# A change to a kernel

A Trainium2 kernel in raw Bass. Each change is traced through the code before it is run; then its result is given, and at the end why.

## The inputs

From the reference program:

~~~python
kernel_name = 'mk_flamingo_gated_d2_seqx_r8_10b4d6'
~~~

The reference program's inputs, by name, type and shape:

~~~text
x: float32 [4, 256, 256]
ctx_1024: float32 [4, 1601, 128]
mask_BxS2_bf1: bool [4, 1601]
g_xattn: float32 [2]
g_ffn: float32 [2]
L0_xattn_Wq: float32 [256, 256]
L0_xattn_bq: float32 [256]
L0_xattn_Wk: float32 [128, 256]
L0_xattn_bk: float32 [256]
L0_xattn_Wv: float32 [128, 256]
L0_xattn_bv: float32 [256]
L0_xattn_Wkv_dca: float32 [128, 512]
L0_xattn_bkv_dca: float32 [512]
L0_xattn_qn_w: float32 [16]
L0_xattn_qn_b: float32 [16]
L0_xattn_kn_w: float32 [16]
L0_xattn_kn_b: float32 [16]
L0_xattn_kn_dca_w: float32 [16]
L0_xattn_kn_dca_b: float32 [16]
L0_xattn_Wo: float32 [256, 256]
L0_xattn_bo: float32 [256]
L0_ffn_sw1: float32 [128, 256]
L0_ffn_swg: float32 [128, 256]
L0_ffn_sw2: float32 [256, 128]
L0_ffn_rw1: float32 [16, 128, 64]
L0_ffn_rwg: float32 [16, 128, 64]
L0_ffn_rw2: float32 [16, 64, 128]
L0_ffn_Wg: float32 [16, 256]
L0_ffn_Wdown: float32 [64, 256]
L0_ffn_Wup: float32 [256, 64]
L0_ffn_biases: float32 [16]
L1_xattn_Wq: float32 [256, 2048]
L1_xattn_Wk: float32 [128, 1024]
L1_xattn_Wv: float32 [128, 1024]
L1_xattn_Wo: float32 [2048, 256]
L1_ffn_W_up: float32 [1024, 256]
L1_ffn_W_gate: float32 [1024, 256]
L1_ffn_W_down: float32 [256, 1024]
~~~

## The kernel

This version passes the check below. Parts that the changes do not touch are left out, as marked.

~~~python
from contextlib import ExitStack
import concourse.bass as bass
from concourse import mybir
F32 = mybir.dt.float32
BF16 = mybir.dt.bfloat16
U8 = mybir.dt.uint8
ALU = mybir.AluOpType
ACT = mybir.ActivationFunctionType
AX = mybir.AxisListType
B, S, D, KD = 4, 256, 256, 128
PR0 = [1, 1, 1, 2]
FOLD0 = 4
WST = 2
LEAD = 17
S2, NDCA = 1601, 16
NMAIN = S2 - NDCA
NKT = 13
TAIL = S2 - 12 * 128
TMAIN = NMAIN - 12 * 128
H = 16
NT = B * S // 128
E = 16
SCALE1 = 1.0 / float(128.0 ** 0.5)
NEG = 1e30
INS = ["x", "ctxT", "ctxk", "mrow", "mcol", "mtail", "gates", "wk0", "wv0", "wo0", "bo0", "prm",
       "sw1T", "swgT", "sw2T", "rw1T", "rwgT", "rw2T", "WgT", "WdT", "WuT", "bias_e",
       "wqT1", "wkT1", "wvT1", "wo1", "wup", "wgate", "wdown", "ident", "seld", "rsel"]
class Lane:
    def __init__(self, eng, sem):
        self.eng, self.sem, self.n, self.seen = eng, sem, 0, {}
    def wait(self, *after):
        for t in after:
            if t is None:
                continue
            if isinstance(t, list):
                self.wait(*t)
                continue
            sem, v = t
            if self.seen.get(id(sem), 0) < v:
                self.seen[id(sem)] = v
                self.eng.wait_ge(sem, v)
    def do(self, f, *after, sig=True):
        self.wait(*after)
        ins = f()
        if not sig:
            return None
        self.n += 1
        ins.then_inc(self.sem, 1)
        return (self.sem, self.n)
    def last(self):
        return (self.sem, self.n) if self.n else None
def program(nc, a, out):
    root = ExitStack()
    with root:
        def sem(name):
            return root.enter_context(nc.semaphore(name))
        engines = (("pe", nc.tensor), ("dve", nc.vector), ("act", nc.scalar), ("pool", nc.gpsimd), ("sp", nc.sync))
        pe, dve, act, pool, sp = (Lane(e, sem("s_" + n)) for n, e in engines)
        V, T, A, G = nc.vector, nc.tensor, nc.scalar, nc.gpsimd
        nd = [0]
        arena = root.enter_context(nc.sbuf_tensor("arena", [128, 207 * 256], F32))
        class Region:
            def __init__(self, lo, hi=207 * 1024):
                self.at, self.hi = lo, hi
        keep = Region(0)
        def sb(name, shape, dt=F32, region=keep):
            n = 1
            for v in shape[1:]:
                n *= v
            size = (n * {F32: 4, BF16: 2, U8: 1}[dt] + 63) // 64 * 64
            lo = region.at
            region.at += size
            assert region.at <= region.hi, (name, region.at, region.hi)
            t_ = arena[0:shape[0], lo // 4:(lo + size) // 4]
            if dt != F32:
                t_ = t_.bitcast(dt)
            t_ = t_[:, 0:n]
            if len(shape) > 2:
                ax = "abcde"[:len(shape) - 1]
                t_ = t_.rearrange(f"p ({' '.join(ax)}) -> p {' '.join(ax)}", **dict(zip(ax, shape[1:])))
            return t_
        def load(dst, src, *after, lane=None):
            nd[0] += 1
            s = sem(f"d{nd[0]}")
            lane = lane or sp
            lane.wait(*after)
            eng = nc.sync if lane is sp else nc.gpsimd
            eng.dma_start(dst, src).then_inc(s, 16)
            return (s, 16)
        class Counted:
            def __init__(self, name):
                self.s, self.n = sem(name), 0
            def start(self, dst, src, *after):
                sp.wait(*after)
                self.n += 16
                nc.sync.dma_start(dst, src).then_inc(self.s, 16)
                return (self.s, self.n)
        def mm(out_, lhsT, rhs, *after, start=True, stop=True, sig=True):
            return pe.do(lambda: T.matmul(out_, lhsT, rhs, start=start, stop=stop, skip_group_check=True),
                         *after, sig=sig)
        def tp(out_, in_, idn, *after, sig=True):
            return pe.do(lambda: T.transpose(out_, in_, idn), *after, sig=sig)
        def barrier():
            ts = [l.last() for l in (pe, dve, act, pool)]
            for l in (pe, dve, act, pool, sp):
                l.wait(ts)
        BK = [root.enter_context(nc.psum_tensor(f"BK{i}", [128, 512], F32)) for i in range(8)]
        BANKS = [b_[:, :] for b_ in BK]
        MB = [BK[4], BK[5]]
        MI = BK[7]
        MBf = [None, None]
        x_sb = sb("x_sb", [128, NT, D])
        idn = sb("idn", [128, 128])
# ... lines 114 to 125 left out
        def ln_batch(b, hold, key, done):
            sl = slice(2 * b, 2 * b + 2)
            t = None
            for i in (2 * b, 2 * b + 1):
                t1 = dve.do(lambda: V.bn_stats(bns[:, i, :], x_sb[:, i, :]), x_tok[i], xnf[0])
                t = dve.do(lambda: V.bn_aggr(mv[:, i, :], bns[:, i, :]), t1)
            t = act.do(lambda: A.activation(rsq[:, sl], mv[:, sl, 1], ACT.Sqrt, bias=cst[:, 0:1]), t, t_c0)
            yield
            tr = dve.do(lambda: V.reciprocal(rst[:, sl], rsq[:, sl]), t)
            for k, i in enumerate((2 * b, 2 * b + 1)):
                t = dve.do(lambda: V.tensor_scalar(xn[:, k, :], x_sb[:, i, :], mv[:, i, 0:1], rst[:, i:i + 1],
                                                   ALU.subtract, ALU.mult), tr, xnf[0])
            yield
            for k in range(2):
                for c in range(2):
                    j = 2 * c + k
                    t1 = tp(BK[7][:, 128 * j:128 * j + 128], xn[:, k, 128 * c:128 * c + 128], idn[:, :], t, hold[key],
                            t_id, sig=(k + c == 2))
            xnf[0] = t1
            hold[key] = done[b] = act.do(lambda: A.copy(xnT[:, :, 256 * b:256 * b + 256],
                                                        BK[7][:, :].rearrange("p (c n) -> p c n", c=2)), t1)
            yield
        KB = 1024
# ... lines 149 to 164 left out
        Q = sb("Q", [128, 2, 8, 512], BF16, L0b)
# ... lines 166 to 173 left out
        NP = 6
# ... lines 175 to 180 left out
        on = sb("on", [128, 16, 16], F32, L0a)
# ... lines 182 to 202 left out
        for lo, hi in ((0, 2), (2, 7)):
            wk3 = wk[:, lo:hi, :].rearrange("p a (h d) -> p (a h) d", d=16)
            ws = wsum[:, 16 * lo:16 * hi]
            t = dve.do(lambda: V.tensor_reduce(ws, wk3, AX.X, ALU.add), t_wk)
            t_wkc.append(dve.do(lambda: V.scalar_tensor_tensor(
                out=wk3, in0=ws.unsqueeze(2).to_broadcast([128, 16 * (hi - lo), 16]), scalar=-1.0 / 16, in1=wk3,
                op0=ALU.mult, op1=ALU.add), t))
        t_rsb = act.do(lambda: A.copy(rsb[:, :, :, :].rearrange("p a b n -> p (a b) n"), rsf), t_rs)
        t_va = []
        for i in range(2):
            t_va.append(pool.do(lambda: G.memset(va[:, i, 0:12, :, 16:17], 1.0)))
            t = pool.do(lambda: G.memset(va[:, i, 12, :, :], 0.0))
            t_va.append(pool.do(lambda: G.memset(va[0:TMAIN, i, 12, :, 16:17], 1.0), t))
        t_q0 = pool.do(lambda: G.memset(Q[:, :, :, :], 0.0))
        t_ss = pool.do(lambda: G.memset(ss[:, :, :], 16.0))
        t_pv0 = dve.do(lambda: V.memset(BK[6][:, :], 0.0))
        t_vone = []
        for i in range(2):
            t_vone.append(dve.do(lambda: V.tensor_scalar(vd[0:TAIL, i, :, 16:17], va[0:TAIL, i, 0, :, 16:17],
                                                         prm[0:TAIL, 8:9], None, ALU.mult), t_va, t_prm))
        lnx = {}
        def grp(ap):
            return ap.rearrange("p (h d) -> p h d", d=16)
        fr = {"bank": {7: None}, "X": [None, None], "xi": 0, "bi": 0, "sq": [t_rsb, t_rsb], "si": 0, "kt": None, "qt": None,
              "kc": None, "kcq": None, "ss": t_ss, "kst": [None, None], "va": [None, None], "Q": [None, None],
              "ctx": [None, None], "PV": t_pv0}
        ktok, qtok, vtok, rowtok0 = {}, {}, {}, {}
        def prep(b, banks):
# ... lines 231 to 233 left out
            def bank():
                i = banks[fr["bi"] % len(banks)]
                fr["bi"] += 1
                return i, BK[i], fr["bank"].get(i)
            def stats(lo, hi, n, t):
                k = fr["si"] % 2
                fr["si"] += 1
                s4 = sq[0:n, 4 * k:4 * k + hi - lo, :]
                t1 = act.do(lambda: A.activation(s4, kc[0:n, lo:hi, :], ACT.Square), t, fr["sq"][k])
                yield
                if b == 0:
                    fr["sq"][k] = dve.do(lambda: V.tensor_reduce(
                        ss[0:n, lo:hi, :], s4.rearrange("p k (h d) -> p k h d", d=16), AX.X, ALU.add), t1, fr["ss"])
                    return fr["sq"][k]
                sv = s4.rearrange("p k (h d) -> p (k h) d", d=16)
                for w in (8, 4, 2):
                    t1 = pool.do(lambda: G.tensor_tensor(sv[:, :, 0:w], sv[:, :, 0:w], sv[:, :, w:2 * w], ALU.add), t1)
                fr["sq"][k] = pool.do(lambda: G.tensor_tensor(
                    ss[0:n, lo:hi, :].rearrange("p k h -> p (k h)").unsqueeze(2), sv[:, :, 0:1], sv[:, :, 1:2], ALU.add),
                    t1, fr["ss"])
                return fr["sq"][k]
            def queries():
                yield from ln_batch(b, fr["bank"], 7, lnx)
                for t2 in range(2):
                    i, bk, bf_ = bank()
                    tok = b * S + t2 * 128
                    mm(bk[:, 0:256], xnT[:, 0, tok:tok + 128], wk[:, 2, :], bf_, lnx[b], t_wkc[1], start=True, stop=False, sig=False)
                    t = mm(bk[:, 0:256], xnT[:, 1, tok:tok + 128], wk[:, 3, :], start=False, stop=True)
                    fr["bank"][i] = t = dve.do(lambda: V.tensor_tensor(kc[:, 14 + t2, :], bk[:, 0:256], wk[:, 6, :],
                                                                       ALU.add), t, fr["kcq"])
                    tq0.append(t)
                    yield
            st, tq0 = [], []
# ... lines 267 to 307 left out
            def scaled(lo, hi, n):
                v = kc[0:n, lo:hi, :].rearrange("p k (h d) -> p (k h) d", d=16)
                eng, ob = (pool, G) if b else (dve, V)
                return eng.do(lambda: ob.tensor_tensor(
                    v, v, ss[0:n, lo:hi, :].rearrange("p k h -> p (k h)").unsqueeze(2)
                    .to_broadcast([n, (hi - lo) * 16, 16]), ALU.mult), t_r)
# ... lines 314 to 317 left out
            def scale_out(bk, i, fill, n, wcol):
                k = fr["xi"] % 2
                fr["xi"] += 1
                fr["bank"][i] = tx = act.do(lambda: A.activation(
                    Xt[:, k, 0:n], bk, ACT.Identity, scale=prm[:, wcol:wcol + 1], bias=prm[:, wcol + 1:wcol + 2]), fill,
                    t_prm, fr["X"][k])
                return k, n, tx
            def split(x_, hi, lo, after):
                k, n, tx = x_
                th = dve.do(lambda: V.tensor_copy(hi, Xt[:, k, 0:n]), tx, after)
                eng, ob = (pool, G) if n > 100 and b else (dve, V)
                fr["X"][k] = eng.do(lambda: ob.tensor_tensor(lo, Xt[:, k, 0:n], hi, ALU.subtract), th)
                return fr["X"][k]
# ... lines 331 to 401 left out
        rowd = [nc.dram_tensor(f"rowd{i}", (16, 128), BF16, kind="Internal").ap() for i in range(2)]
# ... lines 403 to 493 left out
        def out0(b, qd, tpv):
            fr["PV"] = t = act.do(lambda: A.copy(oT[:, :], BK[6][:, :]), tpv, oTf[0])
            yield
            MI_ = BK[7]
# ... lines 498 to 532 left out
            yield
        def chain(*gens):
            for g in gens:
                if g is not None:
                    yield from g
# ... lines 538 to 579 left out
        def router_parts(l_rw):
            old = [pe.last(), act.last(), dve.last()]
            t_rh = pool.do(lambda: G.tensor_copy(rwh[:, :, :], rwf[:, :, :]), *l_rw, old)
            return t_rh, pool.do(lambda: G.tensor_tensor(rwl[:, :, :], rwf[:, :, :], rwh[:, :, :], ALU.subtract), t_rh)
        preps = {0: prep(0, [0, 1, 2, 3, 7])}
        def need(b, p):
            while (b, p) not in ktok:
                next(preps[b])
        LAG0 = 2
        NS0 = 16 * NKT
        mxs = chain(*[max0(g // 4, g % 4, need) for g in range(16)])
        og, nmx, ln0 = iter(()), [0], {}
        def maxima(half):
            while nmx[0] * 26 < (2 * (s_ + LEAD) + half) * 29:
                next(mxs, None)
                nmx[0] += 1
        for s_ in range(-LEAD, NS0 + LAG0):
            kt = s_ % 13
            b, qd = s_ // 52, (s_ // 13) % 4
            if s_ >= 0 and s_ < NS0:
                while (b, qd) not in rowtok0:
                    next(mxs)
                    nmx[0] += 1
                if kt == 0 and qd == 0:
                    for _ in preps[b]:
                        pass
                    if b == B - 1:
                        lf = moe_loads(fr["kst"][0], fr["ctx"][0])
# ... lines 608 to 611 left out
                for _ in range(PR0[s_ % 4]):
                    if b + 1 < B:
                        next(preps[b + 1], None)
            elif s_ < 0:
                next(preps[0], None)
                next(preps[0], None)
            maxima(1)
            if LAG0 <= s_:
                t = value0(s_ - LAG0, lambda: maxima(2))
                sv = s_ - LAG0
                if sv % 13 == 12:
                    for _ in og:
                        pass
                    bv, qv = sv // 52, (sv // 13) % 4
                    og = chain(out0(bv, qv, t), ln_batch(bv, fr["bank"], 7, ln0) if qv == 3 else None)
                    next(og)
                else:
                    next(og, None)
            maxima(2)
        for _ in og:
            pass
        barrier()
        l_w1, l_wd, l_wg, l_be, l_am, l_rw, l_sel, l_r2, l_w2, l_wu = lf
        bf = [None] * 8
        M1 = sb("M1", [128, 2, H, 128], F32, MN)
        N1 = sb("N1", [128, H, D], F32, MN)
        cth = sb("cth", [128, B, S2], BF16, CT)
        ctl = sb("ctl", [128, B, S2], BF16, CT)
        wq1 = sb("wq1", [128, H, D], F32, W1)
# ... lines 641 to 651 left out
        def fold(hs):
            for h in hs:
                for dt in range(2):
                    mm(BANKS[7][:, 128 * dt:128 * dt + 128], wq1[:, h, 128 * dt:128 * dt + 128], wk1[:, h // 2, :], l_wq,
                       l_wk, bf[7], sig=False)
                t = mm(BANKS[7][:, 256:512], wv1[:, h // 2, :], wo1[:, h, :], l_wv, l_wo)
                act.do(lambda: A.copy(M1[:, :, h, :], BANKS[7][:, 0:256].rearrange("p (c n) -> p c n", c=2)), t)
                bf[7] = act.do(lambda: A.copy(N1[:, h, :], BANKS[7][:, 256:512]))
                yield
        def context():
            t_ct = {}
            lc = {0: load(ctf[0], a["ctxT"][0])}
            for b in range(B):
                if b + 1 < B:
                    lc[b + 1] = load(ctf[(b + 1) % 2], a["ctxT"][b + 1], t_ct.get(b - 1), t_rl)
                for _ in range(4):
                    yield
                th = dve.do(lambda: V.tensor_copy(cth[:, b, :], ctf[b % 2]), lc[b])
                t_ct[b] = pool.do(lambda: G.tensor_tensor(ctl[:, b, :], ctf[b % 2], cth[:, b, :], ALU.subtract), th)
                yield
        t_sel = dve.do(lambda: V.tensor_copy(sel[:, :, :], seF[:, 0:E].unsqueeze(2).to_broadcast([128, E, 128])), l_sel)
        for i in range(NT):
            for c in range(2):
                t = mm(BANKS[6][:, 16 * i:16 * i + 16], xnT[:, c, 128 * i:128 * i + 128], wg_[:, c, :], l_wg, ln0[i // 2],
                       start=(c == 0), stop=(c == 1), sig=(c == 1 and i == NT - 1))
        lg = BANKS[6][:, 0:NT * E].rearrange("p (t e) -> p t e", e=E)
        tpr = act.do(lambda: A.activation(pr[:, :, :], lg, ACT.Sigmoid), t)
# ... lines 679 to 681 left out
        t = dve.do(lambda: V.tensor_tensor(pb[:, :, :], pr[:, :, :], be[:, :].unsqueeze(1).to_broadcast([128, NT, E]),
                                           ALU.add), tpr, l_be)
        side = fold(range(H))
        t8 = [dve.do(lambda: V.max(m8[:, i, :], pb[:, i, :]), t) for i in range(NT)]
        HX = {"rr": [None, None], "hh": [None] * 3}
        t_xl, t_hs, xlf = [None, None], [None, None], None
        for ch in range(2):
# ... lines 689 to 701 left out
            t_xl[ch] = xlf = dve.do(lambda: V.scalar_tensor_tensor(
                out=xl[:, ch, :], in0=xlH[:, :], scalar=amk[:, 9:10], in1=xlX[:, :], op0=ALU.mult, op1=ALU.add), t, l_am)
            bf[kb] = t1 = dve.do(lambda: V.tensor_tensor(tt_[:, ch, :], BANKS[kb], r2[:, ch, :], ALU.mult), tr, tm)
            t_hs[ch] = HX["rr"][ch] = pool.do(lambda: G.tensor_tensor(hsh[:, ch, :], tt_[:, ch, :], r2[:, ch, :],
                                                                      ALU.mult), t1, t_rl)
            if ch == 0:
                t9 = [dve.do(lambda: V.match_replace(pw[:, i, :], m8[:, i, :], pb[:, i, :], -3e38), t8[i])
                      for i in range(NT)]
                t = dve.do(lambda: V.tensor_tensor(pb[:, :, :], pb[:, :, :], pw[:, :, :], ALU.not_equal), t9[-1])
                t = dve.do(lambda: V.tensor_tensor(pr[:, :, :], pb[:, :, :], pr[:, :, :], ALU.mult), t)
                t = dve.do(lambda: V.tensor_reduce(sm[:, :], pr[:, :, :], AX.X, ALU.add), t)
                t = dve.do(lambda: V.reciprocal(smr[:, :], sm[:, :]), t)
                t_pw = dve.do(lambda: V.scalar_tensor_tensor(out=pw[:, :, :], in0=pr[:, :, :], scalar=2.5,
                                                             in1=smr[:, :].unsqueeze(2).to_broadcast([128, NT, E]),
                                                             op0=ALU.mult, op1=ALU.mult), t)
        for _ in range(FOLD0):
            next(side)
        t1 = dve.do(lambda: V.tensor_copy(hb[:, 0, :, :], pw[:, :, :]), t_pw)
        t = dve.do(lambda: V.tensor_copy(pw3[:, :, 0, :], hb[:, 0, :, :]), t1)
        t = dve.do(lambda: V.tensor_tensor(pw[:, :, :], pw[:, :, :], pw3[:, :, 0, :], ALU.subtract), t)
        t = dve.do(lambda: V.tensor_copy(hb[:, 1, :, :], pw[:, :, :]), t)
        t = dve.do(lambda: V.tensor_copy(pw3[:, :, 1, :], hb[:, 1, :, :]), t)
        t = dve.do(lambda: V.tensor_tensor(pw3[:, :, 2, :], pw[:, :, :], pw3[:, :, 1, :], ALU.subtract), t)
        t_wT = [None, None]
        for half in range(2):
            for i in range(4):
                tk = 4 * half + i
                tt = tp(BK[6][0:64, 128 * i:128 * i + 128], pw3[:, tk, :, :].rearrange("p a e -> p (a e)"), idn[:, :],
                        t, t_z3, bf[6], sig=(i == 3))
            bf[6] = t_wT[half] = act.do(lambda: A.copy(wT[0:64, 512 * half:512 * half + 512], BK[6][0:64, :]), tt, t_wz)
        ln1, t_ac = {}, [None, None]
        def up(e, ch):
            k = e % 2
            g1, g2, g3 = 3 * k, 3 * k + 1, 3 * k + 2
            for m, gb in ((1, g2), (0, g1)):
                mm(BANKS[gb], rwh[:, m, 128 * e:128 * e + 128], xl[:, ch, :], t_xl[ch], t_rh, bf[gb], start=True,
                   stop=False, sig=False)
                t = mm(BANKS[gb], rwl[:, m, 128 * e:128 * e + 128], xl[:, ch, :], t_rl, start=False, stop=True)
                if m == 1:
                    tg_ = t
            tb = mm(BANKS[g3], sel[:, e, :], wT[:, 512 * ch:512 * ch + 512], t_sel, t_wT[ch], t_wz, bf[g3])
            bf[g2] = t1 = act.do(lambda: A.activation(rr[:, k, :], BANKS[g2], ACT.Relu), tg_, HX["rr"][k])
            t2 = act.do(lambda: A.activation(r2[:, k, :], rr[:, k, :], ACT.Square), t1)
            bf[g1] = HX["rr"][k] = t3 = dve.do(lambda: V.tensor_tensor(tt_[:, k, :], BANKS[g1], r2[:, k, :], ALU.mult),
                                               t2, t)
            s3 = (16 * ch + e) % 3
            bf[g3] = t4 = dve.do(lambda: V.tensor_tensor(hh[:, s3, :], BANKS[g3], tt_[:, k, :], ALU.mult), t3, tb,
                                 HX["hh"][s3])
            return t4
        def tail(ch, banks):
            for i in range(4):
                bk, off = banks[i]
                o = BANKS[bk][:, off:off + 256]
                mm(o, hsh[:, ch, 128 * i:128 * i + 128], w2[:, :], t_hs[ch], l_w2, bf[bk], start=True, stop=False,
                   sig=False)
                t = mm(o, xlX[0:64, 128 * i:128 * i + 128], wu_[0:64, :], t_ac[ch], l_wu, start=False, stop=True)
                tk = 4 * ch + i
                bf[bk] = x_tok[tk] = dve.do(lambda: V.scalar_tensor_tensor(
                    out=x_sb[:, tk, :], in0=o, scalar=tg[:, 2:3], in1=x_sb[:, tk, :], op0=ALU.mult, op1=ALU.add),
                    t, x_tok[tk])
                yield
            HX["acc"] = t
        hist0, ctx_side = [], context()
        for s_ in range(2 * E + 2):
            if s_ < 2 * E:
                hist0.append(up(s_ % E, s_ // E))
            if s_ >= 2:
                p, k = s_ - 2, (s_ - 2) % 3
                HX["hh"][k] = mm(BANKS[6][0:64, :], rw2[:, p % E, :], hh[:, k, :], hist0[p], l_r2, bf[6],
                                 start=(p % E == 0), stop=(p % E == E - 1))
                if p % E == E - 1:
# ... lines 773 to 775 left out
                    if ch == 0:
                        side = chain(side, tail(0, [(7, 0), (7, 256)] * 2), ln_batch(0, bf, 7, ln1),
                                     ln_batch(1, bf, 7, ln1))
            next(side, None)
            next(ctx_side, None)
        for _ in chain(side, ctx_side, tail(1, [(i, 0) for i in range(4)])):
            pass
        barrier()
        CK, L1 = Region(80 * KB, 107 * KB), Region(107 * KB)
# ... lines 785 to 798 left out
        def values(b):
            lk = [load(ckf[:, 0:12, :], a["ctxk"][b, 0:1536, :].rearrange("(k p) d -> p k d", p=128), l_ck.get(b - 1)),
                  load(ckf[0:TAIL, 12, :], a["ctxk"][b, 1536:S2, :])]
            yield
            tk = []
            for m, lo, hi in ((128, 0, 6), (128, 6, 12), (TAIL, 12, 13)):
                th = act.do(lambda: A.copy(ckh[0:m, b, lo:hi, :], ckf[0:m, lo:hi, :]), lk)
                tk.append(pool.do(lambda: G.tensor_tensor(ckl[0:m, b, lo:hi, :], ckf[0:m, lo:hi, :],
                                                          ckh[0:m, b, lo:hi, :], ALU.subtract), th))
                yield
            l_ck[b] = tk
            yield
        ones = sb("ones", [128, 128], F32, L1)
        onb = sb("onb", [128, 128], BF16, L1)
        mrw = sb("mrw", [128, 2, 512], BF16, L1)
        mng = sb("mng", [4, 2, 128], BF16, L1)
        qh = sb("qh", [128, 3, 512], BF16, L1)
        ql = sb("ql", [128, 3, 512], BF16, L1)
        junk = sb("junk", [128, 512], BF16, L1)
        mtl = sb("mtl", [128, 4, TAIL], F32, L1)
        mp1 = sb("mp1", [128, 4, 4], F32, L1)
        mm1 = sb("mm1", [128, 4], F32, L1)
        NR = 4
        P1 = [sb(f"P1_{i}", [128, 512], F32, L1) for i in range(NR)]
        Ph = [sb(f"Ph_{i}", [128, 512], BF16, L1) for i in range(NR)]
        Pl = [sb(f"Pl_{i}", [128, 512], BF16, L1) for i in range(NR)]
        acc = sb("acc", [128, 2, 512], F32, L1)
        dn = sb("dn", [128, 8], F32, L1)
        dg = sb("dg", [128, 4, 128], F32, L1)
        rc = sb("rc", [128, 512], F32, L1)
        oN = sb("oN", [128, H, S], F32, L1)
        tw = [sb(f"tw{i}", [128, 2048], BF16, L1) for i in range(3)]
        wr = sb("wr", [128, 2048], F32, L1)
        qa = sb("qa", [128, 1024], F32, L1)
        qb_ = sb("qb_", [128, 1024], F32, L1)
        asum = sb("asum", [128, 3], F32, L1)
        sc = sb("sc", [128, 3], F32, L1)
        hs_ = sb("hs_", [128, 3, 2], F32, L1)
        on1 = sb("on1", [128, 128], F32, L1)
        t_o1 = pool.do(lambda: G.memset(on1[:, :], 1.0 / (1024 * 256)))
        t_tw = []
        def ternary():
            for i, name in enumerate(("wup", "wgate", "wdown")):
                lw = load(wr[:, :], a[name], t_tw[-1:])
                yield
                t = dve.do(lambda: V.tensor_reduce(asum[:, i:i + 1], wr[:, :], AX.X, ALU.add,
                                                   apply_absolute_value=True), lw)
                yield
                t = mm(PJ[:, 0:1], on1[:, :], asum[:, i:i + 1], t, t_o1, PJf[0])
                PJf[0] = t = dve.do(lambda: V.tensor_scalar(sc[:, i:i + 1], PJ[:, 0:1], 1e-8, None, ALU.add), t)
                t1 = dve.do(lambda: V.tensor_scalar(hs_[:, i, 0:1], sc[:, i:i + 1], 0.5, None, ALU.mult), t)
                t2 = dve.do(lambda: V.tensor_scalar(hs_[:, i, 1:2], sc[:, i:i + 1], -0.5, None, ALU.mult), t)
                yield
                for c in range(2):
                    w_ = slice(1024 * c, 1024 * c + 1024)
                    tp_ = t_tw[-1:]
                    t3 = dve.do(lambda: V.tensor_scalar(qa[:, :], wr[:, w_], hs_[:, i, 0:1], None, ALU.is_gt), t1, tp_)
                    yield
                    t4 = dve.do(lambda: V.tensor_scalar(qb_[:, :], wr[:, w_], hs_[:, i, 1:2], None, ALU.is_lt), t2, tp_)
                    t_tw.append(pool.do(lambda: G.tensor_tensor(tw[i][:, w_], qa[:, :], qb_[:, :], ALU.subtract), t3,
                                        t4))
                    yield
        t_on = pool.do(lambda: G.memset(ones[:, :], 1.0))
        t_ob = pool.do(lambda: G.memset(onb[:, :], 1.0))
        t_mr0 = pool.do(lambda: G.memset(mrw[:, :, :], 0.0))
        S1, PV1, DN1, PJ = [BANKS[0], BANKS[1]], [BANKS[2], BANKS[3]], BANKS[6], BANKS[7]
        S1f, PV1f, DN1f, PJf = [None, None], [None, None], [None], [None]
        MBf = [None, None]
        mask_tok = {}
        l_m8 = [load(mb8[:, :], a["mrow"][0].partition_broadcast(128))]
        mask_free = [None]
        NG = B * 8
        qf = [None] * 3
        qt1 = {}
        row1 = [Counted("s_r1a"), Counted("s_r1b")]
        mrf = [None, None]
        mngf = [None, None]
        rowtok = {}
        def mask_load(b):
            mask_tok[b] = dve.do(lambda: V.tensor_scalar(mbc[:, :], mb8[:, :], 1.0, NEG, ALU.subtract, ALU.mult),
                                 l_m8[0], mask_free[0])
            if b + 1 < B:
                l_m8[0] = load(mb8[:, :], a["mrow"][b + 1].partition_broadcast(128), mask_tok[b])
        def qproj(g):
            b, r = g // 8, g % 3
            for j in range(2):
                h = 2 * (g % 8) + j
                for dt in range(2):
                    t = mm(PJ[:, 256 * j:256 * j + 256], M1[:, dt, h, :], xnT[:, dt, S * b:S * b + S], PJf[0],
                           ln1[b],
                           start=(dt == 0), stop=(dt == 1), sig=(dt == 1))
                yield
            t1 = act.do(lambda: A.copy(qh[:, r, :], PJ), t, qf[r])
            PJf[0] = t2 = dve.do(lambda: V.tensor_tensor(ql[:, r, :], PJ, qh[:, r, :], ALU.subtract), t1)
            qt1[g] = t2
            yield
        mpc = [None]
        jk = [None]
        def max1(g):
            b, r, par = g // 8, g % 3, g % 2
            if g % 8 == 0:
                mask_load(b)
            last = None
            for u in range(4):
                lhs = qh[:, r, 128 * u:128 * u + 128]
                for c in range(3):
                    i = mi[0] % 2
                    mi[0] += 1
                    t = mm(MB[i][:, :], lhs, cth[:, b, 512 * c:512 * c + 512], MBf[i], qt1[g])
                    last = MBf[i] = dve.do(lambda u=u, c=c, i=i: V.tensor_tensor_reduce(
                        out=junk[:, :], in0=MB[i][:, :], in1=mbc[:, 512 * c:512 * c + 512], scale=1.0,
                        scalar=-3e38, op0=ALU.add, op1=ALU.max, accum_out=mp1[:, u, c:c + 1]), t, mask_tok[b], mpc[0],
                        jk[0])
                    jk[0] = last
                    yield
            i = mi[0] % 2
            mi[0] += 1
            for u in range(4):
                t = mm(MB[i][:, TAIL * u:TAIL * u + TAIL], qh[:, r, 128 * u:128 * u + 128], cth[:, b, 1536:S2], MBf[i],
                       sig=(u == 3))
            MBf[i] = t = dve.do(lambda: V.tensor_tensor(
                mtl[:, :, :], MB[i][:, 0:4 * TAIL].rearrange("p (u n) -> p u n", u=4),
                mbc[:, 1536:S2].unsqueeze(1).to_broadcast([128, 4, TAIL]), ALU.add), t)
            t = dve.do(lambda: V.tensor_reduce(mp1[:, :, 3], mtl[:, :, :], AX.X, ALU.max), t)
            mask_free[0] = t
            mpc[0] = t = dve.do(lambda: V.tensor_reduce(mm1[:, :], mp1[:, :, :], AX.X, ALU.max), t, last)
            yield
            t = tp(PJ[0:4, 0:128], mm1[:, :], idn[:, :], t, PJf[0])
            PJf[0] = t = dve.do(lambda: V.tensor_scalar(mng[:, par, :], PJ[0:4, 0:128], -1e20, -1.0, ALU.max, ALU.mult), t,
                                mngf[par])
            yield
            mngf[par] = tw_ = bnc[par].start(rowd[par][0:4, :], mng[:, par, :], t)
            rowtok[g] = row1[par].start(mrw[0:1, par, :], rowd[par][0:4, :].rearrange("(o u) n -> o (u n)", o=1), tw_,
                                        mrf[par], t_mr0)
            yield
        p1f = [None] * NR
        phf = [None] * NR
        LAG = 3
        accf = [None, None]
        p1c = [0]
        rcf = [None]
        MR = [2, 2, 2, 2, 1, 1, 1, 1, 1, 1, 1, 2, 2]
        def scores1(g, kt):
            b, r, par = g // 8, g % 3, g % 2
            n = 128 if kt < 12 else TAIL
            i = stc[0] % 2
            stc[0] += 1
            ks = slice(128 * kt, 128 * kt + n)
            o = S1[i][0:n, :]
            mm(o, cth[:, b, ks], qh[:, r, :], S1f[i], qt1[g], start=True, stop=False, sig=False)
            mm(o, cth[:, b, ks], ql[:, r, :], start=False, stop=False, sig=False)
            mm(o, ctl[:, b, ks], qh[:, r, :], start=False, stop=False, sig=False)
            t = mm(o, onb[:, 0:n], mrw[:, par, :], rowtok[g], start=False, stop=True)
            if kt == NKT - 1:
                qf[r] = mrf[par] = t
            k = p1c[0] % NR
            p1c[0] += 1
            S1f[i] = te = act.do(lambda: A.activation(
                P1[k][0:n, :], o, ACT.Exp, scale=SCALE1, bias=mcb[0:n, b, kt:kt + 1]), t, p1f[k])
            th = act.do(lambda: A.copy(Ph[k][0:n, :], P1[k][0:n, :]), te, phf[k])
            if kt == 1:
                k0, te0 = hist[-1][0], hist[-1][3]
                accd[g] = hist[-1][4] = pool.do(lambda: G.tensor_tensor(acc[:, par, :], P1[k0][:, :], P1[k][:, :],
                                                                        ALU.add), te, te0, accf[par])
            elif kt > 1:
                accd[g] = pool.do(lambda: G.tensor_tensor(acc[0:n, par, :], acc[0:n, par, :], P1[k][0:n, :], ALU.add),
                                  te, accd[g])
            hist.append([k, n, th, te, accd.get(g)])
        def rest1(s_):
            k, n, th, te, tad = hist[s_]
            if s_ % 13 in (2, 5, 8, 11):
                tl = pool.do(lambda: G.tensor_tensor(Pl[k][0:n, :], P1[k][0:n, :], Ph[k][0:n, :], ALU.subtract), th,
                             phf[k])
            else:
                tl = dve.do(lambda: V.tensor_tensor(Pl[k][0:n, :], P1[k][0:n, :], Ph[k][0:n, :], ALU.subtract), th,
                            phf[k])
            hist[s_][2] = tl
            p1f[k] = [tl, tad]
        def value1(s_):
            g, kp = s_ // NKT, s_ % NKT
            b, par = g // 8, g % 2
            k, n, tl, te, _ = hist[s_]
            mm(PV1[par], ckh[0:n, b, kp, :], Ph[k][0:n, :], tl, l_ck[b], PV1f[par], start=(kp == 0), stop=False,
               sig=False)
            mm(PV1[par], ckl[0:n, b, kp, :], Ph[k][0:n, :], start=False, stop=False, sig=False)
            phf[k] = pvt[g] = mm(PV1[par], ckh[0:n, b, kp, :], Pl[k][0:n, :], start=False, stop=(kp == NKT - 1))
# ... lines 985 to 987 left out
        def out1(g):
            b, par = g // 8, g % 2
            ta = accd[g]
            for u in range(4):
                t = mm(DN1[:, 128 * u:128 * u + 128], acc[:, par, 128 * u:128 * u + 128], ones[:, :], ta, DN1f[0],
                       sig=(u == 3))
            accf[par] = t
            t = dve.do(lambda: V.tensor_scalar(dn[:, 0:4], DN1.rearrange("p (u n) -> p u n", u=4)[:, :, 0], 1e-30, None,
                                               ALU.max), t)
            DN1f[0] = t
            t = dve.do(lambda: V.reciprocal(dn[:, 4:8], dn[:, 0:4]), t)
            t = pool.do(lambda: G.tensor_tensor(dg[:, :, :], idn[:, :].unsqueeze(1).to_broadcast([128, 4, 128]),
                                                dn[:, 4:8].unsqueeze(2).to_broadcast([128, 4, 128]), ALU.mult), t, dgf[0])
            yield
            yield
            dgf[0] = t = mm(DN1, ones[:, :], dg[:, :, :].rearrange("p u n -> p (u n)"), t, DN1f[0])
            DN1f[0] = t = act.do(lambda: A.copy(rc[:, :], DN1), t, rcf[0])
            yield
            h = 2 * (g % 8)
            PV1f[par] = rcf[0] = t = dve.do(lambda: V.tensor_tensor(
                oN[:, h:h + 2, :].rearrange("p h n -> p (h n)"), PV1[par], rc[:, :], ALU.mult), t, pvt[g], oNf[0])
            yield
            if g % 8 < 7:
                return
            for t2 in range(2):
                for h in range(H):
                    tt = mm(PJ[:, 0:256], oN[:, h, 128 * t2:128 * t2 + 128], N1[:, h, :], t, PJf[0], start=(h == 0),
                            stop=(h == H - 1), sig=(h == H - 1))
                i = 2 * b + t2
                PJf[0] = x_tok[i] = dve.do(lambda: V.scalar_tensor_tensor(
                    out=x_sb[:, i, :], in0=PJ[:, 0:256], scalar=tg[:, 1:2], in1=x_sb[:, i, :], op0=ALU.mult,
                    op1=ALU.add), tt, x_tok[i])
                yield
            oNf[0] = tt
        for g in range(2):
            for _ in qproj(g):
                pass
        for _ in chain(values(0), max1(0)):
            pass
        ln2 = {}
        bg = chain(values(1), ln_batch(2, PJf, 0, ln1), ln_batch(3, PJf, 0, ln1), values(2), values(3), ternary())
        NS = NG * NKT
        mg = og = iter(())
        for s_ in range(NS + LAG + 1):
            g, kt = s_ // NKT, s_ % NKT
            if kt == 0:
                for _ in mg:
                    pass
                mg = chain(max1(g + 1) if g + 1 < NG else None, qproj(g + 2) if g + 2 < NG else None)
            if kt == LAG + 2 and s_ > NKT:
                for _ in og:
                    pass
                og = chain(out1(g - 1), ln_batch((g - 1) // 8, PJf, 0, ln2) if g % 8 == 0 else None)
            if s_ < NS:
                scores1(g, kt)
            if 1 <= s_ <= NS:
                rest1(s_ - 1)
            for _ in range(MR[kt]):
                next(mg, None)
            if kt > LAG + 1:
                next(og, None)
            if kt % 4 == 1:
                next(bg, None)
            if LAG <= s_ < NS + LAG:
                value1(s_ - LAG)
        for _ in og:
            pass
        for _ in chain(out1(NG - 1), bg):
            pass
        barrier()
        F1 = Region(base, 107 * KB)
        xh = sb("xh", [128, 2, 2, 512], BF16, F1)
        xlo = sb("xlo", [128, 2, 2, 512], BF16, F1)
        NF = 3
        sg = sb("sg", [128, NF, 512], F32, F1)
        u1 = sb("u1", [128, NF, 512], F32, F1)
        hf = sb("hf", [128, NF, 512], F32, F1)
        hhi = sb("hhi", [128, 2, 8, 512], BF16, F1)
        hlo = sb("hlo", [128, 2, 8, 512], BF16, F1)
        fin = sb("fin", [128, NT, D], F32, F1)
        gs = sb("gs", [128, 1], F32, F1)
        bf = [None] * 8
        t_gs = dve.do(lambda: V.tensor_tensor(gs[:, :], tg[:, 3:4], sc[:, 2:3], ALU.mult))
        up = tw[0][:, :].rearrange("p (c e) -> p c e", c=2)
        ga = tw[1][:, :].rearrange("p (c e) -> p c e", c=2)
        dw = tw[2][:, :].rearrange("p (e d) -> p e d", e=8)
        outd = out.rearrange("b (t p) d -> p b t d", p=128)
        stores, t_x2, t_h2, f1f = [], {}, {}, [[None, None] for _ in range(NF)]
        def halves(ch):
            tok = slice(512 * ch, 512 * ch + 512)
            t = act.do(lambda: A.copy(xh[:, ch, :, :], xnT[:, :, tok]), ln2[2 * ch], ln2[2 * ch + 1])
            t_x2[ch] = t, dve.do(lambda: V.tensor_tensor(xlo[:, ch, :, :], xnT[:, :, tok], xh[:, ch, :, :],
                                                         ALU.subtract), t)
            yield
        def hidden(ch, e, k):
            b0, b1 = 2 * k, 2 * k + 1
            es = slice(128 * e, 128 * e + 128)
            for w, bk in ((up, b0), (ga, b1)):
                for x_, tx, c, s0, s1 in ((xh, 0, 0, True, False), (xh, 0, 1, False, False), (xlo, 1, 0, False, False),
                                          (xlo, 1, 1, False, True)):
                    t = mm(BANKS[bk], w[:, c, es], x_[:, ch, c, :], t_x2[ch][tx], bf[bk], start=s0, stop=s1, sig=s1)
                if w is up:
                    tu = t
            t1 = act.do(lambda: A.activation(sg[:, k, :], BANKS[b0], ACT.Sigmoid, scale=sc[:, 0:1]), tu, f1f[k][0])
            bf[b0] = t2 = dve.do(lambda: V.scalar_tensor_tensor(
                out=u1[:, k, :], in0=BANKS[b0], scalar=sc[:, 0:1], in1=sg[:, k, :], op0=ALU.mult, op1=ALU.mult), t1)
            bf[b1] = f1f[k][0] = t3 = dve.do(lambda: V.scalar_tensor_tensor(
                out=hf[:, k, :], in0=BANKS[b1], scalar=sc[:, 1:2], in1=u1[:, k, :], op0=ALU.mult, op1=ALU.mult),
                t2, t, f1f[k][1])
            t4 = act.do(lambda: A.copy(hhi[:, ch, e, :], hf[:, k, :]), t3)
            eng, ob = (pool, G) if e < 6 else (dve, V)
            f1f[k][1] = t5 = eng.do(lambda: ob.tensor_tensor(hlo[:, ch, e, :], hf[:, k, :], hhi[:, ch, e, :],
                                                             ALU.subtract), t4)
            t_h2.setdefault(ch, []).append(t5)
        def project(ch, banks):
            for i in range(4):
                bk, off = banks[i]
                tk = 4 * ch + i
                o = BANKS[bk][:, off:off + 256]
                for e in range(8):
                    for part in (hhi, hlo):
                        t = mm(o, part[:, ch, e, 128 * i:128 * i + 128], dw[:, e, :], t_h2[ch][e], bf[bk],
                               start=(e == 0 and part is hhi), stop=(e == 7 and part is hlo),
                               sig=(e == 7 and part is hlo))
                bf[bk] = tf = dve.do(lambda: V.scalar_tensor_tensor(
                    out=fin[:, tk, :], in0=o, scalar=gs[:, 0:1], in1=x_sb[:, tk, :], op0=ALU.mult, op1=ALU.add), t, t_gs)
                if i % 2:
                    stores.append(load(outd[:, tk // 2, :, :], fin[:, tk - 1:tk + 1, :], tf))
                yield
        side = chain(ln_batch(B - 1, bf, 7, ln2), halves(1))
        next(side)
        for _ in halves(0):
            pass
        next(side)
        for n in range(16):
            ch, e = n // 8, n % 8
            if n == 8:
                for _ in side:
                    pass
                side = project(0, [(6, 0), (7, 0)] * 2)
            hidden(ch, e, n % NF)
            if n in (1, 2, 3, 10, 12, 14):
                next(side, None)
        for _ in chain(side, project(1, [(6, 0), (7, 0), (0, 0), (1, 0)])):
            pass
        sp.wait(stores)
        barrier()
def layout(i):
    import numpy as np
    def f(n):
        return np.asarray(i[n])
    def kt(w, c=2):
        return w.reshape(c, 128, -1).transpose(1, 0, 2)
    z, o = np.zeros, np.ones
    g = "L0_xattn_"
    wm = np.concatenate([f(g + "Wk"), f(g + "Wv")], 1).reshape(128, 16, 2, 16)
    bm = np.concatenate([f(g + "bk"), f(g + "bv")], 0).reshape(16, 2, 16)
    wd, bd = f(g + "Wkv_dca"), f(g + "bkv_dca")
    bc = lambda v: np.broadcast_to(v.reshape(1, 1, 256), (128, 1, 256))
    wk0 = np.concatenate([wm[:, :, 0].reshape(128, 1, 256), wd[:, None, 0:256], kt(f(g + "Wq")),
                          bc(bm[:, 0]), bc(bd[0:256]), bc(f(g + "bq"))], 1)
    wv0 = np.concatenate([wm[:, :, 1].reshape(128, 1, 256), wd[:, None, 256:512], bc(bm[:, 1]), bc(bd[256:512])], 1)
    def col(w):
        return np.tile(w, 8)
    fz = z(128, np.float32)
    om, od = fz.copy(), fz.copy()
    om[[48, 112]] = 1
    od[[49, 113]] = 1
    rsel = z((128, 4, 4, 128), np.float32)
    for p in range(4):
        for r in range(2):
# ... lines 1159 to 1193 left out
    }
    return {k: np.ascontiguousarray(v) for k, v in out.items()}
def kernel(**inputs):
    import concourse.bacc as _bacc
# ... lines 1198 to 1202 left out
    for name in INS:
        v = laid[name]
        arrays[f"in_{name}"] = v
        aps[name] = nc.dram_tensor(f"in_{name}", v.shape, _mybir.dt.from_np(v.dtype), kind="ExternalInput").ap()
    out = nc.dram_tensor("out_0", (4, 256, 256), _mybir.dt.float32, kind="ExternalOutput").ap()
    program(nc, aps, out)
    r = _run(nc, [arrays], core_ids=[0])
    return r.results[0]["out_0"]
~~~

## The check

Each version is built for the chip and then run in the instruction-level simulator with its race detector on. The run must end, and the outputs must be finite and agree with the reference within bounds. A version can fail by a data race, a semaphore race, a deadlock, NaN or inf, wrong values, a read of memory that it has not written, or a refusal by the build. The simulator fills memory that was never written with NaN and refuses most reads of bytes that still belong to an earlier tile.

## Change 1, to the kernel above

~~~diff
--- before.py
+++ after.py
@@ -12,6 +12,10 @@
 FOLD0 = 4
 WST = 2
 LEAD = 17
+MW = 1
+QW = 3
+LEAD1 = 4
+ITEMS1 = 22
 S2, NDCA = 1601, 16
 NMAIN = S2 - NDCA
 NKT = 13
@@ -832,6 +836,7 @@
         qa = sb("qa", [128, 1024], F32, L1)
         qb_ = sb("qb_", [128, 1024], F32, L1)
         asum = sb("asum", [128, 3], F32, L1)
+        as4 = sb("as4", [128, 4], F32, L1)
         sc = sb("sc", [128, 3], F32, L1)
         hs_ = sb("hs_", [128, 3, 2], F32, L1)
         on1 = sb("on1", [128, 128], F32, L1)
@@ -841,8 +846,11 @@
             for i, name in enumerate(("wup", "wgate", "wdown")):
                 lw = load(wr[:, :], a[name], t_tw[-1:])
                 yield
-                t = dve.do(lambda: V.tensor_reduce(asum[:, i:i + 1], wr[:, :], AX.X, ALU.add,
-                                                   apply_absolute_value=True), lw)
+                for q in range(4):
+                    t = dve.do(lambda: V.tensor_reduce(as4[:, q:q + 1], wr[:, 512 * q:512 * q + 512], AX.X, ALU.add,
+                                                       apply_absolute_value=True), lw)
+                    yield
+                t = dve.do(lambda: V.tensor_reduce(asum[:, i:i + 1], as4[:, :], AX.X, ALU.add), t)
                 yield
                 t = mm(PJ[:, 0:1], on1[:, :], asum[:, i:i + 1], t, t_o1, PJf[0])
                 PJf[0] = t = dve.do(lambda: V.tensor_scalar(sc[:, i:i + 1], PJ[:, 0:1], 1e-8, None, ALU.add), t)
@@ -869,7 +877,7 @@
         mask_free = [None]
         NG = B * 8
         qf = [None] * 3
-        qt1 = {}
+        qt1, qt1h = {}, {}
         row1 = [Counted("s_r1a"), Counted("s_r1b")]
         mrf = [None, None]
         mngf = [None, None]
@@ -890,8 +898,9 @@
                 yield
             t1 = act.do(lambda: A.copy(qh[:, r, :], PJ), t, qf[r])
             PJf[0] = t2 = dve.do(lambda: V.tensor_tensor(ql[:, r, :], PJ, qh[:, r, :], ALU.subtract), t1)
-            qt1[g] = t2
-            yield
+            qt1[g], qt1h[g] = t2, t1
+            for _ in range(QW):
+                yield
         mpc = [None]
         jk = [None]
         def max1(g):
@@ -904,7 +913,7 @@
                 for c in range(3):
                     i = mi[0] % 2
                     mi[0] += 1
-                    t = mm(MB[i][:, :], lhs, cth[:, b, 512 * c:512 * c + 512], MBf[i], qt1[g])
+                    t = mm(MB[i][:, :], lhs, cth[:, b, 512 * c:512 * c + 512], MBf[i], qt1h[g])
                     last = MBf[i] = dve.do(lambda u=u, c=c, i=i: V.tensor_tensor_reduce(
                         out=junk[:, :], in0=MB[i][:, :], in1=mbc[:, 512 * c:512 * c + 512], scale=1.0,
                         scalar=-3e38, op0=ALU.add, op1=ALU.max, accum_out=mp1[:, u, c:c + 1]), t, mask_tok[b], mpc[0],
@@ -923,6 +932,8 @@
             mask_free[0] = t
             mpc[0] = t = dve.do(lambda: V.tensor_reduce(mm1[:, :], mp1[:, :, :], AX.X, ALU.max), t, last)
             yield
+            for _ in range(MW):
+                yield
             t = tp(PJ[0:4, 0:128], mm1[:, :], idn[:, :], t, PJf[0])
             PJf[0] = t = dve.do(lambda: V.tensor_scalar(mng[:, par, :], PJ[0:4, 0:128], -1e20, -1.0, ALU.max, ALU.mult), t,
                                 mngf[par])
@@ -937,7 +948,6 @@
         accf = [None, None]
         p1c = [0]
         rcf = [None]
-        MR = [2, 2, 2, 2, 1, 1, 1, 1, 1, 1, 1, 2, 2]
         def scores1(g, kt):
             b, r, par = g // 8, g % 3, g % 2
             n = 128 if kt < 12 else TAIL
@@ -1027,13 +1037,17 @@
         ln2 = {}
         bg = chain(values(1), ln_batch(2, PJf, 0, ln1), ln_batch(3, PJf, 0, ln1), values(2), values(3), ternary())
         NS = NG * NKT
-        mg = og = iter(())
+        og, nm1 = iter(()), [0]
+        mgs = chain(*[gen(g + n) for g in range(NG) for gen, n in ((max1, 1), (qproj, 2)) if g + n < NG])
+        def maxima1(half):
+            while nm1[0] * 26 < (2 * (s_ + LEAD1) + half) * ITEMS1:
+                next(mgs, None)
+                nm1[0] += 1
         for s_ in range(NS + LAG + 1):
             g, kt = s_ // NKT, s_ % NKT
-            if kt == 0:
-                for _ in mg:
-                    pass
-                mg = chain(max1(g + 1) if g + 1 < NG else None, qproj(g + 2) if g + 2 < NG else None)
+            while g < NG and g not in rowtok:
+                next(mgs)
+                nm1[0] += 1
             if kt == LAG + 2 and s_ > NKT:
                 for _ in og:
                     pass
@@ -1042,14 +1056,14 @@
                 scores1(g, kt)
             if 1 <= s_ <= NS:
                 rest1(s_ - 1)
-            for _ in range(MR[kt]):
-                next(mg, None)
+            maxima1(1)
             if kt > LAG + 1:
                 next(og, None)
             if kt % 4 == 1:
                 next(bg, None)
             if LAG <= s_ < NS + LAG:
                 value1(s_ - LAG)
+            maxima1(2)
         for _ in og:
             pass
         for _ in chain(out1(NG - 1), bg):
@@ -1089,11 +1103,18 @@
                 if w is up:
                     tu = t
             t1 = act.do(lambda: A.activation(sg[:, k, :], BANKS[b0], ACT.Sigmoid, scale=sc[:, 0:1]), tu, f1f[k][0])
+            rest()
             bf[b0] = t2 = dve.do(lambda: V.scalar_tensor_tensor(
                 out=u1[:, k, :], in0=BANKS[b0], scalar=sc[:, 0:1], in1=sg[:, k, :], op0=ALU.mult, op1=ALU.mult), t1)
             bf[b1] = f1f[k][0] = t3 = dve.do(lambda: V.scalar_tensor_tensor(
                 out=hf[:, k, :], in0=BANKS[b1], scalar=sc[:, 1:2], in1=u1[:, k, :], op0=ALU.mult, op1=ALU.mult),
                 t2, t, f1f[k][1])
+            late.append((ch, e, k, t3))
+        late = []
+        def rest():
+            if not late:
+                return
+            ch, e, k, t3 = late.pop()
             t4 = act.do(lambda: A.copy(hhi[:, ch, e, :], hf[:, k, :]), t3)
             eng, ob = (pool, G) if e < 6 else (dve, V)
             f1f[k][1] = t5 = eng.do(lambda: ob.tensor_tensor(hlo[:, ch, e, :], hf[:, k, :], hhi[:, ch, e, :],
@@ -1115,9 +1136,9 @@
                     stores.append(load(outd[:, tk // 2, :, :], fin[:, tk - 1:tk + 1, :], tf))
                 yield
         side = chain(ln_batch(B - 1, bf, 7, ln2), halves(1))
-        next(side)
         for _ in halves(0):
             pass
+        next(side)
         next(side)
         for n in range(16):
             ch, e = n // 8, n % 8
@@ -1128,6 +1149,7 @@
             hidden(ch, e, n % NF)
             if n in (1, 2, 3, 10, 12, 14):
                 next(side, None)
+        rest()
         for _ in chain(side, project(1, [(6, 0), (7, 0), (0, 0), (1, 0)])):
             pass
         sp.wait(stores)
~~~

### Trace

1. Hunks in order.
 - Constants `MW=1`, `QW=3`, `LEAD1=4`, `ITEMS1=22`.
 - New `as4` [128,4] F32 in region L1 (64 bytes).
 - `ternary`: the absolute sum is split into four DVE reduces into `as4`, then one into `asum`.
 - `qproj`: stores `qt1h[g]` (the ACT token) and yields `QW` times after the copies. `max1` waits on `qt1h` and yields `MW` more times before the transpose into PJ (bank 7).
 - `MR` is removed. Per-group generators become one chain `mgs`, paced by `maxima1`. The drain at kt 0 becomes `while g < NG and g not in rowtok`. Touched: `qh`/`ql` (3 slots), `mrw`/`mng`/`rowd` (2 slots), MB banks, PJ.
 - `hidden`: `hhi`/`hlo` work moves into `rest()`, one call later.
 - The first `next(side)` moves behind `halves(0)`. A final `rest()` is added.

2. `as4`: the L1 limit is 100 KiB. Part of L1 is allocated in left-out lines, so the total cannot be formed; growth is 64 bytes. Does every reader see written bytes? The four reduces fill columns 0 to 3, and the final reduce waits on the fourth DVE token, which covers the earlier three. The next weight's reduces wait on `lw`, whose load waits on `t_tw[-1:]`. That Pool token follows the compares, which depend on `asum`, so `as4` has been read by then. Closed. All operands are F32 in SBUF on VectorE.

3. `qt1h`: `max1` reads only `qh[:, r]`, written by the ACT copy with token t1. `ql` is read in `scores1`, which still waits on `qt1[g]`. PJ is released by t2. The weaker wait covers everything `max1` touches.

4. `rest()`: `hidden` n appends (ch,e,k,t3), and `hidden` n+1 pops it after its sigmoid. Slot k is reused at n+3, where writing `hf` waits on `f1f[k][1]`, set during n+1. `t_h2[0]` gets its eighth entry in the call for n=8; `project(0)` first runs at n=10. `t_h2[1][7]` comes from the `rest()` after the loop, before `project(1)`. `late` and `rest` are bound before the first call of `hidden`. Nothing is missing.

5. Side order: `halves(0)` needs `ln2[0]` and `ln2[1]`, made by `ln_batch` at groups 8 and 16. The batch 3 normalisation writes `xnT` columns 768 to 1023, while `halves(0)` reads 0 to 511. The third advance, at n=1, sets `ln2[3]`; `halves(1)` runs at n=2. Closed.

6. `mgs` order: max1(1), qproj(2), max1(2), qproj(3), and so on to max1(31). max1(G) always follows qproj(G), and the `while` forces `rowtok[g]` before `scores1(g, 0)`. A group is never started too early. For batch changes, `ln1[2]` is set by the eighth `next(bg)`, in group 2, long before qproj(16). The lower bound holds.

7. Items per block. `max1` yields 12 times in the u/c loops, once after `mpc`, once for MW, once after the `mng` write, once after `rowtok`: 16. `qproj` yields 2 + 3 = 5. A block is 21 items. The pace `nm1*26 < (2*(s_+LEAD1)+half)*22` gives 22 items per 13 steps, plus a lead of about 7. So the chain gains one item on the scores per group. The `while` only adds advances. Nothing caps the lead.

8. Does the lead outrun a slot? The row write is `row1[par].start(mrw[0:1, par, :], ..., tw_, mrf[par], t_mr0)`. `mrf[par]` is set only in `scores1` at `kt == NKT - 1`. max1(g+2) uses the same `par` as group g, so it must be emitted after `scores1(g, 12)` to pick up the right token. Its row write is item 21(g+2)-5 = 21g+37, run when `nm1` = 21g+36.

9. Early trip, g=0: 36*26 = 936, and 936/22 = 42.5, so 2(s+4)+half must reach 43: s=17, half 1. `scores1(0, 12)` was emitted at s=12. The token is right here.

10. Middle trip, g=9: max1(11) writes its row at item 226, `nm1`=225, 225*26 = 5850. At s=128, half 2, the bound is (264+2)*22 = 5852, so item 226 runs there. s=128 is 13*9+11, hence kt 11. `scores1(9, 12)` is emitted at s=129. At item 226 `mrf[1]` is still the token of `scores1(7, 12)`.

11. What orders the DMA then? It waits on `tw_`, the old `mrf[1]` and `t_mr0`. `tw_` comes from the `mng` write, which depends on a PE transpose placed before `scores1(9, 12)`. The later matmul `mm(o, onb[:, 0:n], mrw[:, par, :], rowtok[g])` waits only for `rowtok[9]`, not `rowtok[11]`. So the DMA writes row 0 of `mrw[:, 1, :]` while a matmul reads it, with no order either way.

12. Is the one-item margin at g=9 what decides? g=10: item 247, 246*26 = 6396, needs 291: s=141, half 1, again kt 11, before `scores1(10, 12)` at 142. g=20: item 457, 456*26 = 11856, needs 539: s=265, which is kt 5. Seven key tiles of group 20 then read the slot after the overwrite is issued. The last such group, g=29, is worse. The fault does not hang on a rounding.

13. The `qh` slots: qproj(g+3) writes slot g%3 at item 21g+40, waiting on `qf[r]`, also set at `scores1(g, 12)`. It is emitted early once 26g+32 exceeds (21g+39)*26/22, that is 24.82g+46.1, so from g=12. The ACT copy then overwrites queries that group g still has to read, under a token from group g-3. This is the same fault in a second buffer.

14. PJ stays guarded by `PJf[0]`, and the MB banks by `MBf`, whatever the lead. `mbc` is protected by `mask_free`, set and used inside the same chain. These do not add a fault.

15. Weighing: from group 9 on, the pacing lets max1(g+2) reuse group g's `mrw` slot with a stale release token; from group 12 `qh` joins. Emission order is fixed by the Python loop, so the missing waits occur on every schedule. Wrong values are likely as well, but the unordered DMA write against the PE read is met first. The forecast is a data race on `mrw`.

Verdict before the run: it fails with a data race (chance of passing: 4 in 100).

### Result

The version failed with a data race.

~~~text
RaceCondition: Single-core race (core 0)
WRITE(arena) without proper synchronization with prior op READ(arena) which is PE instruction #4084, but this WRITE is only synchronized with PE instructions through #4077. The current op is SDMA packets on HWDGE queue of SP (qSPDynamicHW) engines 0 (#121 on engine 0).
Prior Instruction I-11761 :  PE Matmult out=[dt.float32@BK1_set:[[512, 65], [1, 512]]] in=[dt.bfloat16@arena_set+63264:[[105984, 128], [1, 512]], dt.bfloat16@arena_set+62624:[[105984, 128], [1, 65]]] start_tensor_calc=False stop_tensor_calc=True tile_size=(128, 128) tile_position=(0, 0)  update:S[s_pe]++1
Current Instruction I-11756 :  SP DMACopy wait:S[s_bn1]>=224 out=[dt.bfloat16@arena_set+63264:[[105984, 1], [1, 512]]] in=[dt.bfloat16@rowd1_set:[[512, 1], [1, 512]]] queue=qSPDynamicHW mode=Copy oob_is_err=True cce_op=AluOpType.bypass single_packet=False ant_dge_precooked=True  update:S[s_r1b]+=16
~~~

## Trying a fix

Step 10 found this, with steps 11 and 13. The read is the 65-column tail key tile, kt 12, into BK1; the write `I-11756` is the row DMA, emitted before matmul `I-11761`. `ITEMS1 = 22` must match the 21-item block, which also keeps `qh` in step.

~~~diff
--- before.py
+++ after.py
@@ -16,5 +16,5 @@
 QW = 3
 LEAD1 = 4
-ITEMS1 = 22
+ITEMS1 = 21
 S2, NDCA = 1601, 16
 NMAIN = S2 - NDCA
~~~

At 21 items the lead stays constant: max1(g+2) writes its row at s=13g+18 and qproj(g+3) copies at 13g+20, both after `scores1(g, 12)` at 13g+12. The risk is PJ, which qproj holds across yields without a token. Its three steps fall between kt 5, half 2, and kt 7, half 1; there `og` only takes an empty step of `out1` and `bg` does not advance. Left-out lines remain a small risk. Chance of passing: 90 in 100.

The patched version passed the check.

The pass bears out the pacing cause in the simulator; the patched version was not run on a chip. The patch cures the fault and gives up only the growing lead. "must match" is too strong: against the stale tokens, with `LEAD1 = 4`, `ITEMS1` need only not exceed 21. PJ stays safe through step positions alone; joining `qproj`'s matmuls and copies in one step would mend that. The unrelated hunks were not tested alone.

## Why change 1 failed

The rule comes from the code: a slot's release token must be read after the Python loop has set it. In `scores1`, `qf[r] = mrf[par] = t` is set only at `kt == NKT - 1`. The old drain at `kt == 0`, which built the next two generators only then, protected these lines.

PJ needs a rule too: `PJf[0]` names the last finished use, so it does not guard a `qproj` that has filled PJ but not yet copied it. At `ITEMS1 = 22`, `qproj(19)` runs its last matmuls at s=217, half 1, and its copies at half 2. Between them `next(og, None)` at kt 9 runs the projection of `out1(15)` into `PJ[:, 0:256]`. No run shows this; at 21 the three steps keep their place in each group.

A chip could be harmed too: by g=29 the row write is issued at kt 0, with twelve tiles still to read, and no semaphore orders them (not run).

The trace in hindsight. The forecast before the first run was right, by the real cause. Steps 7, 8 and 10 decided it, and they hold on recount. Step 13's second buffer also holds (344 against 343.9 at g=12). Step 14 is wrong about PJ: `PJf[0]` does not guard it whatever the lead, as the order at s=217 shows. Step 15's remark that wrong values are likely is a guess that no run shows. The result settles that the checker objects to `mrw` first. The pass of the patched version, which keeps `as4`, `qt1h` and `rest()`, fits steps 2 to 5.

To carry over. When a drain per group is replaced by one generator chain paced by a constant, count the yields per block against that constant, and check at a late group that every slot's release token is set before the chain reads it. Check also that no other user of a buffer runs between two yields that hold it.
